# A change to a kernel

A Trainium2 kernel in Tile for eight cores. Each change is traced through the code before it is run; then its result is given, and at the end why.

## The inputs

From the reference program:

~~~python
kernel_name = 'mk_xattn_ffn_d2_seqx_r8_2cc354'
~~~

The reference program's inputs, by name, type and shape, before any split over the cores:

~~~text
x: bfloat16 [2, 512, 128]
ctx_1024: bfloat16 [2, 77, 128]
L0_xattn_Wq: bfloat16 [128, 128]
L0_xattn_bq: bfloat16 [128]
L0_xattn_Wk: bfloat16 [128, 128]
L0_xattn_bk: bfloat16 [128]
L0_xattn_Wv: bfloat16 [128, 128]
L0_xattn_bv: bfloat16 [128]
L0_xattn_scale: bfloat16 [1, 1, 128]
L0_ffn_Wr: bfloat16 [8, 128]
L0_ffn_W1: bfloat16 [8, 512, 128]
L0_ffn_W2: bfloat16 [8, 128, 256]
L1_xattn_Wq: bfloat16 [128, 128]
L1_xattn_Wkv: bfloat16 [128, 256]
L1_ffn_W1: bfloat16 [512, 128]
L1_ffn_b1: bfloat16 [512]
L1_ffn_W2: bfloat16 [128, 512]
L1_ffn_b2: bfloat16 [128]
~~~

## The kernel

This version passes the check below.

~~~python
from concourse import bass, masks, mybir
F32 = mybir.dt.float32
BF = mybir.dt.bfloat16
I16 = mybir.dt.int16
ACT = mybir.ActivationFunctionType
ALU = mybir.AluOpType
AX = mybir.AxisListType
ENG = mybir.EngineType
J = 77
CORES = ("core_a", "core_b", "hbm")
def input_shard_spec():
    return {
        "x": ("core_a", ("core_b", "hbm"), None),
        "ctx_1024": ("core_a", None, None),
        "L0_ffn_W1": (CORES, None, None),
        "L0_ffn_W2": (CORES, None, None),
    }
def kernel(tc, ins, outs):
    nc = tc.nc
    V, S, PE, G_, SP = nc.vector, nc.scalar, nc.tensor, nc.gpsimd, nc.sync
    out = outs[0]
    PSUM = bass.MemoryType.PSUM
    with (
        tc.tile_pool(name="sb", bufs=1) as sb,
        tc.tile_pool(name="ps", bufs=1, space=PSUM) as ps,
        tc.manual_schedule(engines={ENG.PE, ENG.DVE, ENG.Activation, ENG.Pool, ENG.SP}),
    ):
        def T(shape, dt=BF, name=None):
            return sb.tile(list(shape), dt, name=name)
        def P(tag, shape=(128, 512), dt=F32):
            return ps.tile(list(shape), dt, name="p_" + tag, tag=tag)
        def cols(name, k):
            return T([128, k], F32, name=name)
        w1a = [T([128, 8, 256], name=f"w1a{g}") for g in range(2)]
        w2a = T([128, 2, 8, 128], name="w2a")
        every = [T([128, 4, 128], name=f"every{h}") for h in range(2)]
        body(tc, nc, ins, out, T, P, cols, w1a, w2a, every)
def body(tc, nc, ins, out, T, P, cols, w1a, w2a, every):
    V, S, PE, G_, SP = nc.vector, nc.scalar, nc.tensor, nc.gpsimd, nc.sync
    sc = T([128, 1], name="sc")
    wz = T([128, 128], name="wz")
    ident = T([128, 128], name="ident")
    V.memset(wz[:], 0.0)
    V.memset(ident[:], 1.0)
    bkc = T([128, 1], name="bkc")
    bvb = T([128, 128], name="bvb")
    G_.dma_start(out=sc[:], in_=ins["L0_xattn_scale"][0].rearrange("a d -> d a"))
    G_.dma_start(out=bkc[:], in_=ins["L0_xattn_bk"][:].unsqueeze(1))
    G_.affine_select(out=ident[:], in_=ident[:], pattern=[[-1, 128]], compare_op=ALU.is_equal, fill=0.0,
                     base=0, channel_multiplier=1)
    G_.dma_start(out=bvb[:J], in_=ins["L0_xattn_bv"][:].unsqueeze(0).to_broadcast([J, 128]))
    with tc.collective(replica_groups=[list(range(8))], shared_outs=[t[:] for t in (*w1a, w2a, *every)], sems=5) as cc:
        sem_wv, sem_wg, sem_w2, *sem_out = cc.sems
        ctx, x = T([128, 128], name="ctx"), T([128, 128], name="x")
        wk, wq, wv = (T([128, 128], name=n) for n in ("wk", "wq", "wv"))
        bqr, ones = T([128, 128], name="bqr"), T([128, 128], name="ones")
        V.memset(bqr[:], 0.0)
        V.memset(ones[:], 1.0)
        b1r, b2r = T([1, 512], name="b1r"), T([1, 128], name="b2r")
        wr = T([8, 128], name="wr")
        w1 = T([128, 4, 128], name="w1")
        w2 = T([128, 256], name="w2")
        lq, lkv = T([128, 128], name="lq"), T([128, 256], name="lkv")
        f1, f2 = T([128, 4, 128], name="f1"), T([128, 512], name="f2")
        loads = (
            (x[:], ins["x"][0]),
            (ctx[:J], ins["ctx_1024"][0]),
            (wk[:], ins["L0_xattn_Wk"][:]),
            (wq[:], ins["L0_xattn_Wq"][:]),
            (wv[:], ins["L0_xattn_Wv"][:]),
            (bqr[0:1], ins["L0_xattn_bq"][:].unsqueeze(0)),
            (w1[:], ins["L0_ffn_W1"][0].rearrange("(b p) c -> p b c", b=4)),
            (w2[:], ins["L0_ffn_W2"][0]),
            (lq[:], ins["L1_xattn_Wq"][:]),
            (lkv[:], ins["L1_xattn_Wkv"][:]),
            (f1[:], ins["L1_ffn_W1"][:].rearrange("(p t) c -> p t c", t=4)),
            (f2[:], ins["L1_ffn_W2"][:]),
        )
        for o, i in loads:
            SP.dma_start(out=o, in_=i)
        S.preload_act_table_set("natural_log_exp_and_others")
        identf = T([128, 128], F32, name="identf")
        hm = T([128, 144], F32, name="hm")
        onesr = T([1, 128], name="onesr")
        onesf = T([128, 128], F32, name="onesf")
        onesc = T([128, 1], name="onesc")
        vaug = T([128, 144], name="vaug")
        m192 = cols("m192", 1)
        stats = {n: cols("st" + n, 12) for n in "abcd"}
        x3 = T([128, 129], F32, name="x3")
        V.memset(x3[:, 128:129], (128 * 1e-5) ** 0.5)
        V.memset(identf[:], 1.0)
        V.memset(hm[:], 1.0)
        for n in "abcd":
            V.memset(stats[n][:, 6:12], 0.0)
            V.memset(stats[n][:, 8:9], 128 * 1e-5)
        V.memset(m192[:], -192.0)
        V.memset(onesr[:], 1.0)
        V.memset(onesc[:], 1.0)
        V.memset(vaug[:J, 128:144], 1.0)
        V.memset(onesf[:], 1.0)
        hs = [T([128, 4, 128], name=f"h{h}") for h in range(2)]
        for h in range(2):
            V.memset(hs[h][:, :, 64 - 64 * h:128 - 64 * h], 0.0)
        for ap, pat in ((hm[:, 0:128], [[8, 16], [0, 8]]), (hm[:, 128:144], [[8, 16]])):
            G_.affine_select(out=ap, in_=ap, pattern=[[-s, n] for s, n in pat],
                             compare_op=ALU.is_ge, fill=0.0, base=0, channel_multiplier=1)
            G_.affine_select(out=ap, in_=ap, pattern=pat,
                             compare_op=ALU.is_ge, fill=0.0, base=7, channel_multiplier=-1)
        G_.affine_select(out=identf[:], in_=identf[:], pattern=[[-1, 128]], compare_op=ALU.is_equal, fill=0.0,
                         base=0, channel_multiplier=1)
        cm = T([128, 129], name="cm")
        V.memset(cm[:, 128:129], 1.0 / 128)
        G_.tensor_scalar(out=cm[:, 0:128], in0=identf[:], scalar1=1.0, scalar2=-1.0 / 128, op0=ALU.mult, op1=ALU.add)
        hmr, r6 = T([128, 144], F32, name="hmr"), cols("r6", 1)
        def moments(xin, name):
            st, ag = stats[name], cols("ag" + name, 2)
            V.bn_stats(out=st[:, 0:6], in_=xin)
            V.bn_aggr(out=ag[:], in_=st[:])
            return ag
        def rstd_act(ag, name):
            rs = cols("rs" + name, 2)
            S.activation(out=rs[:, 0:1], in_=ag[:, 1:2], func=ACT.Ln)
            S.activation(out=rs[:, 1:2], in_=rs[:, 0:1], func=ACT.Exp, scale=-0.5)
            return rs[:, 1:2]
        def norm(xin, rs, name, bank):
            xn = T([128, 128], name="xn" + name)
            V.tensor_scalar(out=xn[:], in0=xin, scalar1=rs, scalar2=None, op0=ALU.mult)
            pt = P(bank, (128, 128), BF)
            PE.transpose(pt[:], xn[:], ident[:])
            return pt
        def xT(pt, name):
            xt = T([128, 128], name="xt" + name)
            V.tensor_copy(out=xt[:], in_=pt[:])
            return xt
        pz = P("w0", (128, 512))
        def warm(n):
            for _ in range(n):
                PE.matmul(pz[:, 0:128], lhsT=wz[:], rhs=wz[:], start=True, stop=True)
        junk = cols("junk", 8)
        def observe(k, ap):
            V.tensor_copy(out=junk[:, k:k + 1], in_=ap)
        warm(19)
        stA, agA, rsA = stats["a"], cols("aga", 2), cols("rsA", 2)
        V.bn_stats(out=stA[:, 0:6], in_=x[:])
        V.bn_aggr(out=agA[:], in_=stA[:])
        pos, spc = cols("pos", 1), cols("spc", 6)
        V.scalar_tensor_tensor(out=spc[:, 0:1], in0=sc[:], scalar=-1.0, in1=sc[:], op0=ALU.mult, op1=ALU.max)
        xc = T([128, 128], name="xc")
        V.tensor_scalar(out=xc[:], in0=x[:], scalar1=agA[:, 0:1], scalar2=None, op0=ALU.subtract)
        pc = P("c0", (128, J), BF)
        PE.transpose(pc[:], ctx[:J], ident[:J, :J])
        ctxT = T([128, J], name="ctxT")
        V.tensor_copy(out=ctxT[:], in_=pc[:])
        S.activation(out=rsA[:, 0:1], in_=agA[:, 1:2], func=ACT.Ln)
        S.activation(out=spc[:, 1:2], in_=spc[:, 0:1], func=ACT.Exp, scale=-1.0)
        S.activation(out=rsA[:, 1:2], in_=rsA[:, 0:1], func=ACT.Exp, scale=-0.5)
        S.activation(out=spc[:, 2:3], in_=spc[:, 1:2], func=ACT.Ln, bias=1.0)
        V.tensor_scalar(out=pos[:], in0=sc[:], scalar1=0.0, scalar2=None, op0=ALU.max)
        warm(4)
        pk = P("g0", (128, J))
        PE.matmul(pk[:], lhsT=wk[:], rhs=ctxT[:], start=True, stop=True)
        warm(3)
        ptA = norm(xc[:], rsA[:, 1:2], "a", "c1")
        k1, k2, k3, k6 = (T([128, J], name=n) for n in ("k1", "k2", "k3", "k6"))
        k0 = T([128, J], name="k0")
        V.tensor_scalar(out=k0[:], in0=pk[:], scalar1=bkc[:], scalar2=0.0, op0=ALU.add, op1=ALU.max)
        V.tensor_scalar(out=k1[:], in0=k0[:], scalar1=1e-6, scalar2=None, op0=ALU.add)
        S.activation(out=spc[:, 4:5], in_=spc[:, 2:3], func=ACT.Ln, bias=pos[:])
        lk1 = T([128, J], F32, name="lk1")
        r26 = T([128, 2], name="r26")
        rq = T([128, 1], name="rq")
        S.activation(out=lk1[:], in_=k0[:], func=ACT.Ln, bias=1e-6)
        S.activation(out=r26[:, 0:1], in_=spc[:, 4:5], func=ACT.Exp, scale=-2.0)
        S.activation(out=k6[:], in_=lk1[:], func=ACT.Exp, scale=6.0)
        S.activation(out=r26[:, 1:2], in_=spc[:, 4:5], func=ACT.Exp, scale=-6.0)
        S.activation(out=r6[:], in_=spc[:, 4:5], func=ACT.Exp, scale=-6.0)
        G_.dma_start(out=wr[:], in_=ins["L0_ffn_Wr"][:])
        G_.tensor_scalar(out=hmr[:], in0=hm[:], scalar1=r6[:], scalar2=None, op0=ALU.mult)
        permf = T([128, 2, 16, 4], F32, name="permf")
        G_.tensor_copy(out=permf[:], in_=identf[:].rearrange("p (a h b) -> p h a b", h=2, b=4))
        xt = xT(ptA, "a")
        V.tensor_tensor(out=k2[:], in0=k1[:], in1=k1[:], op=ALU.mult)
        V.tensor_scalar(out=rq[:], in0=r26[:, 0:1], scalar1=1e12, scalar2=None, op0=ALU.mult)
        V.tensor_tensor(out=k3[:], in0=k2[:], in1=k1[:], op=ALU.mult)
        w1m, w2m = [T([128, 256], name=f"w1m{g}") for g in range(2)], T([128, 2, 128], name="w2m")
        pv = P("v0", (128, 128))
        PE.matmul(pv[:J], lhsT=ctxT[:], rhs=wv[:], start=True, stop=True)
        pq = P("v1", (128, 128))
        PE.matmul(pq[:], lhsT=bqr[:], rhs=ones[:], start=True, stop=False)
        PE.matmul(pq[:], lhsT=wq[:], rhs=xt[:], start=False, stop=True)
        pab, pab2 = P("c0", (128, 1)), P("w1", (128, 2))
        PE.matmul(pab2[:J, 0:1], lhsT=k2[:], rhs=r26[:, 0:1], start=True, stop=True)
        lnk = cols("lnk", 4)
        S.activation(out=lnk[:J, 0:1], in_=pab2[:J, 0:1], func=ACT.Ln)
        S.activation(out=lnk[:J, 3:4], in_=lnk[:J, 0:1], func=ACT.Exp, scale=0.5)
        PE.matmul(pab[:J], lhsT=k6[:], rhs=r26[:, 1:2], start=True, stop=True)
        pw = P("g1", (128, 128), BF)
        PE.transpose(pw[:J], k3[:], ident[:])
        warm(3)
        pw1 = P("v0", (128, 4, 128), BF)
        for b in (2, 3, 0, 1):
            PE.transpose(pw1[:, b, :], w1[:, b, :], ident[:])
        q1, q2, q3, q6 = (T([128, 128], name=n) for n in ("q1", "q2", "q3", "q6"))
        lw = T([128, 128], F32, name="lw")
        V.tensor_scalar(out=q1[:], in0=pq[:], scalar1=0.0, scalar2=1e-6, op0=ALU.max, op1=ALU.add)
        k3T = T([128, 128], name="k3T")
        V.tensor_tensor(out=vaug[:J, 0:128], in0=pv[:J], in1=bvb[:J], op=ALU.add)
        V.tensor_scalar(out=k3T[:J], in0=pw[:J], scalar1=lnk[:J, 3:4], scalar2=None, op0=ALU.mult)
        S.activation(out=lnk[:J, 1:2], in_=pab[:J], func=ACT.Ln)
        S.activation(out=lnk[:J, 2:3], in_=lnk[:J, 1:2], func=ACT.Exp, scale=-0.5)
        S.activation(out=lw[:], in_=q1[:], func=ACT.Ln)
        S.activation(out=q6[:], in_=lw[:], func=ACT.Exp, scale=6.0)
        vs = T([128, 144], name="vs")
        V.tensor_scalar(out=vs[:J], in0=vaug[:J], scalar1=lnk[:J, 2:3], scalar2=None, op0=ALU.mult)
        V.tensor_tensor(out=q2[:], in0=q1[:], in1=q1[:], op=ALU.mult)
        V.tensor_tensor(out=q3[:], in0=q2[:], in1=q1[:], op=ALU.mult)
        S.copy(out=w1m[1][:].rearrange("c (b p) -> c b p", b=2), in_=pw1[:, 2:4, :])
        cc.remote_dma_broadcast_einops(w1a[1][:], w1m[1][:], remote_sem=sem_wg, repeat="R c f -> S c R f")
        warm(2)
        observe(0, hmr[:, 143:144])
        pkv = P("g0", (128, 144))
        PE.matmul(pkv[:], lhsT=k3T[:J], rhs=vs[:J], start=True, stop=True)
        pabq = P("c1", (128, 1))
        PE.matmul(pabq[:], lhsT=q2[:], rhs=rq[:], start=True, stop=True)
        lnq = cols("lnq", 4)
        S.activation(out=lnq[:, 0:1], in_=pabq[:], func=ACT.Ln)
        S.activation(out=lnq[:, 3:4], in_=lnq[:, 0:1], func=ACT.Exp, scale=-0.5)
        PE.matmul(pab2[:, 1:2], lhsT=q6[:], rhs=r26[:, 1:2], start=True, stop=True)
        S.activation(out=lnq[:, 1:2], in_=pab2[:, 1:2], func=ACT.Ln)
        S.activation(out=lnq[:, 2:3], in_=lnq[:, 1:2], func=ACT.Exp, scale=0.5)
        kvb = T([128, 144], name="kvb")
        V.tensor_tensor(out=kvb[:], in0=pkv[:], in1=hmr[:], op=ALU.mult)
        V.tensor_copy(out=w1m[0][:].rearrange("c (b p) -> c b p", b=2), in_=pw1[:, 0:2, :])
        cc.remote_dma_broadcast_einops(w1a[0][:], w1m[0][:], remote_sem=sem_wv, repeat="R c f -> S c R f")
        pw2 = P("g1", (128, 2, 128), BF)
        w2v = w2[:].rearrange("c (p h) -> c h p", h=2)
        for h in range(2):
            PE.transpose(pw2[:, h, :], w2v[:, h], ident[:])
        warm(3)
        warm(2)
        pn = P("c0", (128, 144))
        PE.matmul(pn[:], lhsT=q3[:], rhs=kvb[:], start=True, stop=True)
        S.copy(out=w2m[:], in_=pw2[:])
        for h in range(2):
            cc.remote_dma_broadcast_einops(w2a[:, h], w2m[:, h, :], remote_sem=sem_w2,
                                           repeat="R (q t) c -> S (R q) t c", sizes={"q": 16, "t": 8})
        G_.dma_start(out=b1r[:], in_=ins["L1_ffn_b1"][:].unsqueeze(0))
        G_.dma_start(out=b2r[:], in_=ins["L1_ffn_b2"][:].unsqueeze(0))
        observe(1, lnq[:, 2:3])
        pl = P("v1", (128, 128))
        PE.matmul(pl[:], lhsT=lq[:], rhs=cm[:, 0:128], start=True, stop=True)
        lqT = T([128, 128], name="lqT")
        pl2 = P("g0", (128, J))
        PE.matmul(pl2[:], lhsT=lkv[:, 0:128], rhs=ctxT[:], start=True, stop=True)
        lk = T([128, J], name="lk")
        pwr = P("v0", (128, 8), BF)
        PE.transpose(pwr[:], wr[:], ident[:8, :8])
        wrb = T([128, 8], name="wrb")
        S.copy(out=lqT[:], in_=pl[:])
        S.copy(out=lk[:], in_=pl2[:])
        S.copy(out=wrb[:], in_=pwr[:])
        warm(4)
        pv1 = P("g1", (128, J))
        PE.matmul(pv1[:], lhsT=lkv[:, 128:256], rhs=ctxT[:], start=True, stop=True)
        lvT = T([128, J], name="lvT")
        lv1 = T([128, 129], name="lv1")
        G = T([128, J], name="G")
        wrt = cols("wrt", 8)
        S.copy(out=lvT[:], in_=pv1[:])
        pG = P("g0", (128, J))
        PE.matmul(pG[:], lhsT=lqT[:], rhs=lk[:], start=True, stop=True)
        S.activation(out=G[:], in_=pG[:], func=ACT.Copy, scale=-float(128 ** -0.5))
        pwr2 = P("v1", (128, 8))
        PE.matmul(pwr2[:], lhsT=cm[:, 0:128], rhs=wrb[:], start=True, stop=True)
        S.copy(out=wrt[:], in_=pwr2[:])
        pv2 = P("v0", (128, 129))
        PE.matmul(pv2[:J], lhsT=lvT[:], rhs=cm[:], start=True, stop=True)
        S.copy(out=lv1[:J], in_=pv2[:J])
        warm(5)
        fsrc = (f1[:].rearrange("p t c -> p (t c)"), f2[:])
        fs = cols("fs", 6)
        fa = [T([128, 512], name=f"fa{i}") for i in range(2)]
        qa = [T([128, 512], name=f"qa{i}") for i in range(2)]
        qb = [T([128, 512], name=f"qb{i}") for i in range(2)]
        qt = [T([128, 4, 128], name=f"qt{i}") for i in range(2)]
        pm = P("g1", (128, 2))
        def magnitude(i):
            for t in range(4):
                PE.matmul(pm[:, i:i + 1], lhsT=fa[i][:, t * 128:t * 128 + 128], rhs=onesc[:], start=(t == 0), stop=(t == 3))
        def absolute(i):
            V.tensor_scalar(out=fa[i][:].bitcast(I16), in0=fsrc[i].bitcast(I16), scalar1=0x7FFF, scalar2=None,
                            op0=ALU.bitwise_and)
        den = cols("den", 16)
        V.scalar_tensor_tensor(out=den[:], in0=lnq[:, 2:3].to_broadcast([128, 16]), scalar=lnq[:, 3:4],
                               in1=pn[:, 128:144], op0=ALU.mult, op1=ALU.add)
        rden = T([128, 16, 1], F32, name="rden")
        V.reciprocal(out=rden[:, :, 0], in_=den[:])
        warm(3)
        at = T([128, 16, 8], F32, name="at")
        V.tensor_tensor(out=at[:], in0=pn[:, 0:128].rearrange("p (h d) -> p h d", d=8),
                        in1=rden[:].to_broadcast([128, 16, 8]), op=ALU.mult)
        x1 = T([128, 128], F32, name="x1")
        V.tensor_tensor(out=x1[:], in0=at[:].rearrange("p h d -> p (h d)"), in1=x[:], op=ALU.add)
        px = P("v1", (128, 128))
        PE.transpose(px[:], x1[:], identf[:])
        agB = moments(x1[:], "b")
        absolute(0)
        x1c = T([128, 128], F32, name="x1c")
        V.tensor_scalar(out=x1c[:], in0=x1[:], scalar1=agB[:, 0:1], scalar2=None, op0=ALU.subtract)
        absolute(1)
        warm(3)
        def quant(i):
            G_.tensor_scalar(out=qa[i][:], in0=fsrc[i], scalar1=fs[:, 4 + i:5 + i], scalar2=192.0, op0=ALU.mult, op1=ALU.add)
        def clip(i):
            V.tensor_scalar(out=qb[i][:], in0=qa[i][:], scalar1=193.0, scalar2=191.0, op0=ALU.min, op1=ALU.max)
        def flip(i, tag):
            p = P(tag, (128, 4, 128), BF)
            for t in range(4):
                src = qb[i][:, t * 128:(t + 1) * 128] if i == 0 else qb[i][:].rearrange("c (p t) -> c p t", t=4)[:, :, t]
                PE.transpose(p[:, t, :], src, ident[:])
            return p
        x1t = T([128, 128], F32, name="x1t")
        rs = cols("rsb", 2)
        S.activation(out=rs[:, 0:1], in_=agB[:, 1:2], func=ACT.Ln)
        S.copy(out=x1t[:], in_=px[:])
        S.activation(out=rs[:, 1:2], in_=rs[:, 0:1], func=ACT.Exp, scale=-0.5)
        rB = rs[:, 1:2]
        S.preload_act_table_set("silu_and_others")
        plg = P("c1", (128, 8))
        PE.matmul(plg[:], lhsT=x1t[:], rhs=wrt[:], start=True, stop=True)
        mx, rt = cols("mx", 8), cols("rt", 4)
        warm(1)
        ptB = norm(x1c[:], rB, "b", "c0")
        warm(1)
        magnitude(0)
        magnitude(1)
        pms = cols("pms", 2)
        V.max(out=mx[:], in_=plg[:])
        xt = xT(ptB, "b")
        V.tensor_scalar(out=rt[:, 0:1], in0=mx[:, 0:1], scalar1=mx[:, 1:2], scalar2=rB, op0=ALU.subtract, op1=ALU.mult)
        S.activation(out=rt[:, 1:2], in_=rt[:, 0:1], func=ACT.Tanh, scale=0.5)
        ra, rAB = T([128, 8, 1], F32, name="ra"), T([128, 2, 8, 16], name="rAB")
        V.tensor_scalar(out=ra[:, :, 0], in0=plg[:], scalar1=mx[:, 1:2], scalar2=0.5, op0=ALU.is_ge, op1=ALU.mult)
        V.tensor_copy(out=pms[:], in_=pm[:])
        V.scalar_tensor_tensor(out=rAB[:, 1], in0=plg[:].unsqueeze(2).to_broadcast([128, 8, 16]), scalar=mx[:, 0:1],
                               in1=ra[:].to_broadcast([128, 8, 16]), op0=ALU.is_ge, op1=ALU.subtract)
        cc.wait_inc(sem_wg, 16, acquire=[w1a[1][:]])
        cc.wait_inc(sem_wv, 16, acquire=[w1a[0][:]])
        cc.wait_inc(sem_w2, 32, acquire=[w2a[:]])
        def w1blk(g, k, t):
            return w1a[g][:].rearrange("c r (q t) -> c (r q) t", t=16)[:, :, 4 * k + t]
        def gate(k, bank):
            pg = P(bank, (128, 4, 128))
            for t in range(4):
                PE.matmul(pg[:, t, :], lhsT=w1blk(1, k, t), rhs=xt[:], start=True, stop=True)
            s = T([128, 4, 128], name=f"silu{k}")
            S.activation(out=s[:], in_=pg[:], func=ACT.Silu)
            return s
        def val(k, tag):
            p = P(tag, (128, 4, 128))
            for t in range(4):
                PE.matmul(p[:, t, :], lhsT=w1blk(0, k, t), rhs=xt[:], start=True, stop=True)
            return p
        po = P("c1", (128, 128))
        def down(k, a, blocks=range(4)):
            for t in blocks:
                PE.matmul(po[:], lhsT=a[:, t, :], rhs=w2a[:, t % 2, 2 * k + t // 2, :], start=(k + t == 0), stop=(k + t == 6))
        def prod(k, s, p):
            a = T([128, 4, 128], name=f"sv{k}")
            V.tensor_tensor(out=a[:], in0=p, in1=s[:], op=ALU.mult)
            return a
        def weigh(k, a, eng=V):
            b = T([128, 4, 128], name=f"act{k}")
            eng.tensor_tensor(out=b[:], in0=a[:], in1=rwb[:].to_broadcast([128, 4, 128]), op=ALU.mult)
            return b
        PE.matmul(pz[:, 0:128], lhsT=w1a[1][:, 0, 0:128], rhs=wz[:], start=True, stop=True)
        dg = T([128, 128], name="dg")
        G_.tensor_copy(out=rAB[:, 0], in_=ra[:].to_broadcast([128, 8, 16]))
        V.tensor_scalar(out=dg[:], in0=ident[:], scalar1=rt[:, 1:2], scalar2=None, op0=ALU.mult)
        rwb = T([128, 1, 128], BF, name="rwb")
        ss = [T([128, 4, 128], name=f"silu{k}") for k in range(2)]
        aa = [T([128, 4, 128], name=f"sv{k}") for k in range(2)]
        pgs = [[P(b, (128, 2, 128)) for b in bs] for bs in (("g0", "c0"), ("w1", "v1"))]
        pzv = pz[:].rearrange("p (t n) -> p t n", t=4)
        p0a, p1a = P("v0", (128, 2, 128)), P("g1", (128, 2, 128))
        p1b = P("v0", (128, 2, 128))
        pvs = [[p0a[:], pzv[:, 0:2]], [p1a[:], p1b[:]]]
        prw = P("c1", (128, 128))
        a0, a1 = aa
        def silu(k, h):
            S.activation(out=ss[k][:, 2 * h:2 * h + 2], in_=pgs[k][h][:], func=ACT.Silu)
        def sv(k, h):
            r = slice(2 * h, 2 * h + 2)
            V.tensor_tensor(out=aa[k][:, r], in0=pvs[k][h], in1=ss[k][:, r], op=ALU.mult)
        def products(g, out, k, t):
            PE.matmul(out[t // 2][:, t % 2, :], lhsT=w1blk(g, k, t), rhs=xt[:], start=True, stop=True)
        for t in range(4):
            products(1, pgs[0], 0, t)
        for t in range(4):
            products(0, pvs[0], 0, t)
        for h in range(2):
            silu(0, h)
            sv(0, h)
        for t in range(4):
            products(1, pgs[1], 1, t)
        silu(1, 0)
        silu(1, 1)
        for t in (0, 1):
            products(0, pvs[1], 1, t)
        for k, r in enumerate((ident, dg)):
            PE.matmul(prw[:], lhsT=rAB[:, k].rearrange("p e q -> p (e q)"), rhs=r[:], start=(k == 0), stop=(k == 1))
        pg2 = P("g0", (128, 4, 128))
        for t in range(4):
            PE.matmul(pg2[:, t, :], lhsT=w1blk(1, 2, t), rhs=xt[:], start=True, stop=True)
        for t in (2, 3):
            products(0, pvs[1], 1, t)
        S.copy(out=rwb[:, 0, :], in_=prw[:])
        s2 = T([128, 4, 128], name="silu2")
        S.activation(out=s2[:], in_=pg2[:], func=ACT.Silu)
        sv(1, 0)
        sv(1, 1)
        b0 = weigh(0, a0, G_)
        s3 = gate(3, "c0")
        p2 = val(2, "w1")
        for t in range(4):
            PE.matmul(pzv[:, t, :], lhsT=w1blk(0, 3, t), rhs=xt[:], start=True, stop=True)
        v3 = T([128, 4, 128], name="v3")
        S.copy(out=v3[:], in_=pzv)
        pm2 = P("v1", (128, 2))
        PE.matmul(pm2[:], lhsT=onesf[:], rhs=pms[:], start=True, stop=True)
        b1 = T([128, 4, 128], name="act1")
        b1w = T([128, 4, 128], name="act1v")
        def weigh1(lo, hi, eng, o):
            eng.tensor_tensor(out=o[:, lo:hi], in0=a1[:, lo:hi], in1=rwb[:].to_broadcast([128, hi - lo, 128]), op=ALU.mult)
        weigh1(2, 4, G_, b1)
        weigh1(0, 1, V, b1w)
        a2 = prod(2, s2, p2[:])
        b2 = T([128, 4, 128], name="act2")
        b2w = T([128, 4, 128], name="act2w")
        V.tensor_tensor(out=b2[:, 0:3], in0=a2[:, 0:3], in1=rwb[:].to_broadcast([128, 3, 128]), op=ALU.mult)
        G_.tensor_tensor(out=b2w[:, 3:4], in0=a2[:, 3:4], in1=rwb[:], op=ALU.mult)
        S.preload_act_table_set("natural_log_exp_and_others")
        a3 = prod(3, s3, v3[:])
        weigh1(1, 2, V, b1w)
        b3, b3w = T([128, 4, 128], name="act3"), T([128, 4, 128], name="act3w")
        V.tensor_tensor(out=b3[:, 0:3], in0=a3[:, 0:3], in1=rwb[:].to_broadcast([128, 3, 128]), op=ALU.mult)
        V.tensor_tensor(out=b3w[:, 3:4], in0=a3[:, 3:4], in1=rwb[:], op=ALU.mult)
        V.tensor_scalar(out=fs[:, 2:4], in0=pm2[:], scalar1=1.0 / 65536, scalar2=1e-8, op0=ALU.mult, op1=ALU.max)
        V.reciprocal(out=fs[:, 4:6], in_=fs[:, 2:4])
        quant(0)
        quant(1)
        down(0, b0)
        down(2, b2, (0, 1, 2))
        down(1, b1, (2, 3))
        down(1, b1w, (0, 1))
        down(2, b2w, (3,))
        down(3, b3, (0, 1, 2))
        down(3, b3w, (3,))
        warm(6)
        x2b = T([128, 128], name="x2b")
        x2 = T([128, 128], F32, name="x2")
        V.tensor_tensor(out=x2b[:], in0=po[:], in1=x1[:], op=ALU.add)
        agC = moments(x2b[:], "c")
        V.scalar_tensor_tensor(out=x2[:], in0=po[:], scalar=agC[:, 0:1], in1=x1[:], op0=ALU.subtract, op1=ALU.add)
        pt = P("c0", (128, 128), BF)
        PE.transpose(pt[:], x2b[:], ident[:])
        warm(5)
        x2T = T([128, 128], name="x2T")
        S.copy(out=x2T[:], in_=pt[:])
        rC = rstd_act(agC, "c")
        pS = P("c0", (128, J))
        PE.matmul(pS[:], lhsT=x2T[:], rhs=G[:], start=True, stop=True)
        sm = cols("sm", 4)
        observe(2, pS[:, 0:1])
        sS = P("v0", (128, J))
        V.tensor_scalar(out=sS[:], in0=pS[:], scalar1=rC, scalar2=None, op0=ALU.mult, op1=ALU.min, accum_out=sm[:, 0:1])
        clip(0)
        warm(11)
        pr = T([128, J], name="pr")
        S.activation(out=pr[:], in_=sS[:], func=ACT.Exp, bias=sm[:, 0:1], scale=-1.0)
        clip(1)
        def shift(i, p):
            V.tensor_scalar(out=qt[i][:], in0=p[:], scalar1=192.0, scalar2=None, op0=ALU.subtract)
        V.tensor_reduce(out=sm[:, 1:2], in_=pr[:], axis=AX.X, op=ALU.add)
        pT = P("c1", (128, 128), BF)
        PE.transpose(pT[:J], pr[:], ident[:])
        fl0 = flip(0, "g0")
        prT = T([128, 128], name="prT")
        V.tensor_copy(out=prT[:J], in_=pT[:J])
        V.reciprocal(out=sm[:, 2:3], in_=sm[:, 1:2])
        S.activation(out=qt[0][:], in_=fl0[:], func=ACT.Identity, bias=m192[:])
        pO = P("c0", (128, 129))
        PE.matmul(pO[:], lhsT=prT[:J], rhs=lv1[:J], start=True, stop=True)
        pF = [P(f"v{h}", (128, 128)) for h in range(2)]
        for h in range(2):
            PE.matmul(pF[h][:], lhsT=onesr[:], rhs=b2r[:], start=True, stop=False)
        b1v = b1r[:].rearrange("a (p t) -> a p t", t=4)
        ph = [P(f"g{1 - h}", (128, 4, 64)) for h in range(2)]
        for h in range(2):
            for t in range(4):
                PE.matmul(ph[h][:, t, :], lhsT=b1v[:, :, t], rhs=onesr[:, 0:64], start=(t == 0), stop=False)
        fl1 = flip(1, "w1")
        warm(5)
        V.scalar_tensor_tensor(out=x3[:, 0:128], in0=pO[:, 0:128], scalar=sm[:, 2:3], in1=x2[:], op0=ALU.mult, op1=ALU.add)
        sq = T([128, 129], F32, name="sq")
        ssD, lnD, rsD, m3 = (cols(n, 1) for n in ("ssD", "lnD", "rsD", "m3"))
        V.scalar_tensor_tensor(out=sq[:], in0=x3[:], scalar=1.0, in1=x3[:], op0=ALU.mult, op1=ALU.mult, accum_out=ssD[:])
        S.activation(out=lnD[:], in_=ssD[:], func=ACT.Ln, scale=1.0 / 128)
        S.activation(out=rsD[:], in_=lnD[:], func=ACT.Exp, scale=-0.5)
        S.preload_act_table_set("gelu_and_others")
        V.scalar_tensor_tensor(out=m3[:], in0=pO[:, 128:129], scalar=sm[:, 2:3], in1=agC[:, 0:1], op0=ALU.mult, op1=ALU.add)
        x3m = T([128, 128], F32, name="x3m")
        V.tensor_scalar(out=x3m[:], in0=x3[:, 0:128], scalar1=m3[:], scalar2=None, op0=ALU.add)
        def residual(h):
            PE.matmul(pF[h][:], lhsT=permf[:].rearrange("p h a b -> p (h a b)"), rhs=x3m[:], start=False, stop=False)
        xnD = T([128, 128], name="xnD")
        V.tensor_scalar(out=xnD[:], in0=x3[:, 0:128], scalar1=rsD[:], scalar2=None, op0=ALU.mult)
        shift(1, fl1)
        ptD = P("c1", (128, 128), BF)
        PE.transpose(ptD[:], xnD[:], ident[:])
        residual(0)
        xt = xT(ptD, "d")
        mine = [T([128, 128], name=f"mine{h}") for h in range(2)]
        for h in range(2):
            r = slice(64 * h, 64 * h + 64)
            xh = xt[:].rearrange("c (a h b) -> c h a b", h=2, b=4)[:, h]
            for t in range(4):
                PE.matmul(ph[h][:, t, :], lhsT=qt[0][:, t, :], rhs=xh, start=False, stop=(t == 3))
            S.activation(out=hs[h][:, :, r], in_=ph[h][:], func=ACT.Gelu)
        residual(1)
        for h in range(2):
            r = slice(64 * h, 64 * h + 64)
            for t in range(4):
                PE.matmul(pF[h][:], lhsT=hs[h][:, t, :], rhs=qt[1][:, t, :], start=False, stop=(t == 3))
            V.tensor_copy(out=mine[h][r], in_=pF[h][r])
            cc.remote_dma_broadcast_einops(every[h][:], mine[h][r], remote_sem=sem_out[h],
                                           repeat="R (a b) f -> S (R a) b f", sizes={"a": 16, "b": 4})
        for h in range(2):
            cc.wait_inc(sem_out[h], 16, acquire=[every[h][:]])
    ov = out[:, :, :].flatten_outer_dims().rearrange("(p h b) d -> h p (b d)", h=2, b=4)
    for h in range(2):
        SP.dma_start(out=ov[h], in_=every[h][:].rearrange("p b f -> p (b f)"))
~~~

## The check

Each version is built for the chip and then run in the instruction-level simulator with its race detector on. The run must end, and the outputs must be finite and agree with the reference within bounds. A version can fail by a data race, a semaphore race, a deadlock, NaN or inf, wrong values, a read of memory that it has not written, or a refusal by the build. The simulator fills memory that was never written with NaN and refuses most reads of bytes that still belong to an earlier tile. Tile gives a tile its slot at its first write; tiles of one tag take their slots in the order in which the code first writes them, while other ready work may be reordered; a deadlock over slots is found when the kernel is built. The race detector takes semaphore waits and drains, with what follows from them, as order. Queue order serves between TensorE's matmuls and transposes, except in the row-tile case below; on another engine it does not order a compute instruction's write after an earlier compute instruction's read, whatever the distance. It also counts as data races, when nothing orders them, two engines on one PSUM bank and 32-partition quadrant, reads included; two matmuls from different row tiles of one tiling mode into one bank and quadrant; and two Pool instructions in which different Q7 cores both read or both write the same 16 partitions, the cores being counted from each operand's start partition. A wait on an engine's compute instruction covers its earlier compute instructions. Most reads of SBUF or PSUM bytes last written under another tensor's name are refused, padding included.

## Change 1, to the kernel above

~~~diff
--- before.py
+++ after.py
@@ -176,7 +176,7 @@
         S.activation(out=r26[:, 1:2], in_=spc[:, 4:5], func=ACT.Exp, scale=-6.0)
         S.activation(out=r6[:], in_=spc[:, 4:5], func=ACT.Exp, scale=-6.0)
         G_.dma_start(out=wr[:], in_=ins["L0_ffn_Wr"][:])
-        G_.tensor_scalar(out=hmr[:], in0=hm[:], scalar1=r6[:], scalar2=None, op0=ALU.mult)
+        G_.tensor_tensor(out=hmr[:], in0=hm[:], in1=r6[:].to_broadcast([128, 144]), op=ALU.mult)
         permf = T([128, 2, 16, 4], F32, name="permf")
         G_.tensor_copy(out=permf[:], in_=identf[:].rearrange("p (a h b) -> p h a b", h=2, b=4))
         xt = xT(ptA, "a")
@@ -193,7 +193,6 @@
         PE.matmul(pab2[:J, 0:1], lhsT=k2[:], rhs=r26[:, 0:1], start=True, stop=True)
         lnk = cols("lnk", 4)
         S.activation(out=lnk[:J, 0:1], in_=pab2[:J, 0:1], func=ACT.Ln)
-        S.activation(out=lnk[:J, 3:4], in_=lnk[:J, 0:1], func=ACT.Exp, scale=0.5)
         PE.matmul(pab[:J], lhsT=k6[:], rhs=r26[:, 1:2], start=True, stop=True)
         pw = P("g1", (128, 128), BF)
         PE.transpose(pw[:J], k3[:], ident[:])
@@ -206,28 +205,29 @@
         V.tensor_scalar(out=q1[:], in0=pq[:], scalar1=0.0, scalar2=1e-6, op0=ALU.max, op1=ALU.add)
         k3T = T([128, 128], name="k3T")
         V.tensor_tensor(out=vaug[:J, 0:128], in0=pv[:J], in1=bvb[:J], op=ALU.add)
-        V.tensor_scalar(out=k3T[:J], in0=pw[:J], scalar1=lnk[:J, 3:4], scalar2=None, op0=ALU.mult)
         S.activation(out=lnk[:J, 1:2], in_=pab[:J], func=ACT.Ln)
+        S.activation(out=lnk[:J, 3:4], in_=lnk[:J, 0:1], func=ACT.Exp, scale=0.5)
         S.activation(out=lnk[:J, 2:3], in_=lnk[:J, 1:2], func=ACT.Exp, scale=-0.5)
         S.activation(out=lw[:], in_=q1[:], func=ACT.Ln)
         S.activation(out=q6[:], in_=lw[:], func=ACT.Exp, scale=6.0)
+        V.tensor_scalar(out=k3T[:J], in0=pw[:J], scalar1=lnk[:J, 3:4], scalar2=None, op0=ALU.mult)
         vs = T([128, 144], name="vs")
         V.tensor_scalar(out=vs[:J], in0=vaug[:J], scalar1=lnk[:J, 2:3], scalar2=None, op0=ALU.mult)
         V.tensor_tensor(out=q2[:], in0=q1[:], in1=q1[:], op=ALU.mult)
+        observe(0, hmr[:, 143:144])
         V.tensor_tensor(out=q3[:], in0=q2[:], in1=q1[:], op=ALU.mult)
         S.copy(out=w1m[1][:].rearrange("c (b p) -> c b p", b=2), in_=pw1[:, 2:4, :])
         cc.remote_dma_broadcast_einops(w1a[1][:], w1m[1][:], remote_sem=sem_wg, repeat="R c f -> S c R f")
         warm(2)
-        observe(0, hmr[:, 143:144])
         pkv = P("g0", (128, 144))
         PE.matmul(pkv[:], lhsT=k3T[:J], rhs=vs[:J], start=True, stop=True)
         pabq = P("c1", (128, 1))
         PE.matmul(pabq[:], lhsT=q2[:], rhs=rq[:], start=True, stop=True)
         lnq = cols("lnq", 4)
         S.activation(out=lnq[:, 0:1], in_=pabq[:], func=ACT.Ln)
-        S.activation(out=lnq[:, 3:4], in_=lnq[:, 0:1], func=ACT.Exp, scale=-0.5)
         PE.matmul(pab2[:, 1:2], lhsT=q6[:], rhs=r26[:, 1:2], start=True, stop=True)
         S.activation(out=lnq[:, 1:2], in_=pab2[:, 1:2], func=ACT.Ln)
+        S.activation(out=lnq[:, 3:4], in_=lnq[:, 0:1], func=ACT.Exp, scale=-0.5)
         S.activation(out=lnq[:, 2:3], in_=lnq[:, 1:2], func=ACT.Exp, scale=0.5)
         kvb = T([128, 144], name="kvb")
         V.tensor_tensor(out=kvb[:], in0=pkv[:], in1=hmr[:], op=ALU.mult)
~~~

### Trace

1. The diff, hunk by hunk.
 - Hunk 1: `hmr` goes from a Pool `tensor_scalar` with pointer `r6` to a Pool `tensor_tensor` with `in1=r6[:].to_broadcast([128, 144])`; SBUF, F32.
 - Hunk 2: the Exp writing `lnk[:J, 3:4]` leaves its place after the Ln of `pab2`.
 - Hunk 3: that Exp returns after the Ln writing `lnk[:J, 1:2]`. `k3T` (reads `pw`, tag g1) moves below `q6`'s lines, just before `vs`. `observe(0, ...)` moves before `q3`. The Exp for `lnq[:, 3:4]` moves after the Ln for `lnq[:, 1:2]`.
 - No new name, tag, semaphore or size.

2. Is the new operand legal on Pool? `hm`, `hmr` and `r6` are F32 SBUF tiles, so there is no PSUM operand. `r6` is `cols("r6", 1)`, that is [128, 1]; stretching it gives step 0 over 144 elements. The same form, `lnq[:, 2:3].to_broadcast([128, 16])`, is already a tensor input on VectorE, and `G_.tensor_copy(out=rAB[:, 0], in_=ra[:].to_broadcast(...))` streams an inner step 0 on Pool. Pool `tensor_tensor` with a broadcast `in1` also occurs in `weigh(0, a0, G_)`. Shapes are 144 against 144.

3. Does the value change? Before: hm[p, j] * r6[p]. After: the same product, both in fp32. The mask entries are 0 or 1, so the result is r6[p] or 0 exactly.

4. Which accesses does the new Pool op have beside it? `hm` comes from earlier `affine_select`s on Pool, and `r6` from the ACT Exp one line group above; both are tile accesses, so Tile emits the waits. All operands start at partition 0, so core k touches partitions 16k to 16k+15 in each neighbour, and `permf` next writes other bytes. No core crosses another's partitions.

5. Is `lnk[:J, 3:4]` written before it is read? The ACT order is now: Ln col 0, Ln col 1, Exp col 3 from col 0, Exp col 2 from col 1, Ln `lw`, Exp `q6`. `k3T` reads col 3 for rows 0 to 76, exactly the rows written. No write to col 0 intervenes, so the Exp sees the same input. The ACT read after its own earlier write needs a semaphore, and Tile generates that as for the neighbouring pairs.

6. Could ACT and VectorE block each other? Ln col 1 waits on the `pab` matmul, which needs `k6` and `r26`, both earlier on ACT, and tag c0, freed by the earlier `ctxT` copy. Ln `lw` needs `q1`, the first VectorE line of the group. VectorE then runs `vaug`, which needs `pv` and `bvb`, and only then `k3T`, which needs col 3. So ACT needs only `q1`, and VectorE reaches `q1` without col 3. No cycle.

7. Does the later `k3T` hold a slot someone needs too early? `pw` in g1 now lives longer. The next g1 tile is `pw2`, transposed after `pkv`, `pabq` and the `q6` matmul. PE stops at `pkv` until `k3T` and `vs` are done anyway, and those need only PE work before `pkv`. `pw1` in v0 waits for `vaug`, which still precedes `k3T`. The slot chain is satisfiable.

8. The `observe` move: VectorE now reads `hmr[:, 143:144]` before `q3`. Pool's `hmr` waits on `hm` and `r6`; `r6` stands after `k6` on ACT, whose input `k0` was produced by VectorE long before. Pool needs nothing from `q3` or later. The DMA of `wr` ahead of it on Pool depends on an input only. So VectorE resumes. `kvb` still follows the observed `hmr`.

9. `lnq`: the Exp to col 3 reads col 0, which is intact, and its output is read by `den`. It remains ahead of the col 2 Exp, so `observe(1, lnq[:, 2:3])` covers it too. `pabq`'s only PSUM reader is the Ln of col 0, unmoved.

10. Bank conflicts: the `pab2` bank w1 has ACT reading col 0 and PE later writing col 1. The PE write needs `q6`, which ACT produces after that read, so it is ordered. The moved Exps touch SBUF alone; `k3T` reads g1, whose next PE write waits for its release.

11. Weighing: no hunk yields a fault. The riskiest new access is Pool's broadcast read of `r6`, closed by its earlier ACT Exp write and the tracked dependence; the moved `k3T` is closed by `pkv` needing it before `pw2` enters g1. The forecast is a pass.

Verdict before the run: it passes the check (chance of passing: 94 in 100).

### Result

The version passed the check.

## Why change 1 passed

A near version read memory that it had not written, or went out of bounds:

~~~text
concourse.bass_interp.WorkerFailure: Worker process crashed during simulation: 1 (exit code 1), 2 (exit code 1), 3 (exit code 1), 4 (exit code 1), 5 (exit code 1), 6 (exit code 1), 7 (exit code 1), 8 (exit code 1)
Worker 1 raised RuntimeError: Attempt to read data for sbuf tensor lnk_282 (id: 70) accessed memory that's uninitialized
(The other workers' errors are in this exception's `raised`, and on stderr.)
~~~

From that version to this one:

~~~diff
--- before.py
+++ after.py
@@ -206,5 +206,4 @@
         k3T = T([128, 128], name="k3T")
         V.tensor_tensor(out=vaug[:J, 0:128], in0=pv[:J], in1=bvb[:J], op=ALU.add)
-        V.tensor_scalar(out=k3T[:J], in0=pw[:J], scalar1=lnk[:J, 3:4], scalar2=None, op0=ALU.mult)
         S.activation(out=lnk[:J, 1:2], in_=pab[:J], func=ACT.Ln)
         S.activation(out=lnk[:J, 3:4], in_=lnk[:J, 0:1], func=ACT.Exp, scale=0.5)
@@ -212,4 +211,5 @@
         S.activation(out=lw[:], in_=q1[:], func=ACT.Ln)
         S.activation(out=q6[:], in_=lw[:], func=ACT.Exp, scale=6.0)
+        V.tensor_scalar(out=k3T[:J], in0=pw[:J], scalar1=lnk[:J, 3:4], scalar2=None, op0=ALU.mult)
         vs = T([128, 144], name="vs")
         V.tensor_scalar(out=vs[:J], in0=vaug[:J], scalar1=lnk[:J, 2:3], scalar2=None, op0=ALU.mult)
~~~

The change could most easily have broken at `lnk[:J, 3:4]`, because its only writer moved down past several lines. It holds because the reader moved too. `S.activation(out=lnk[:J, 3:4], in_=lnk[:J, 0:1], func=ACT.Exp, scale=0.5)` now stands above `V.tensor_scalar(out=k3T[:J], in0=pw[:J], scalar1=lnk[:J, 3:4], ...)`, and both cover the same `:J` rows, so the tracked dependence runs from write to read.

The near version has the Exp in its new place but leaves the `k3T` line above it. Under that order the read of column 3 has no earlier writer in the code, so nothing can make it wait. The simulator reports `sbuf tensor lnk_282` read as uninitialized. The message names the tensor and not the instruction; it is the `k3T` read, since the two versions differ only in that line's place, no other line reads column 3 of `lnk`, and the version with the line moved passes.

The deciding rule comes from the code's order and the message: in straight code, a tracked dependence of a read on a write exists only if the write stands earlier in the code.

The other moved Exp, to `lnq[:, 3:4]`, still stands far above its reader, the `den` line. In Pool's new product, `r6` is written by an Exp printed before it.

The trace in hindsight. The forecast was right. Step 5 decided it: it found the writer of column 3, the rows 0 to 76 and the reader that follows, which is exactly what the near version lacks. Step 7 holds on the code: `pkv` needs `k3T`, and `pw2` in g1 is transposed after `pkv`, so the longer life of `pw` costs no slot. Step 10 holds: the PE write to `pab2` column 1 needs `q6`, which comes after the column 0 Ln on ACT. The result settles the doubts about Pool's broadcast `in1` (step 2) and a blocking cycle (step 6), for the build and simulator; the chip is not run. Step 8 slips in one detail: the input of `k6` is `lk1`, which ACT computes from `k0`, and not `k0` itself; the order it argues for stands.

To carry over. When a producer is moved later in a Tile kernel, find every reader of the exact columns and rows it writes and check that each still stands below it. A reader left above has no write to wait for if the moved producer is the only writer of what it reads.
